# A change to a kernel

A Trainium2 kernel in raw Bass. Each change is traced through the code before it is run; then its result is given, and at the end why.

## The inputs

From the reference program:

~~~python
kernel_name = 'mk_gnn_ffn_d2_gnn_r8_5fb8da'
~~~

The reference program's inputs, by name, type and shape:

~~~text
x: float32 [6250, 256]
src: int32 [100000]
dst: int32 [100000]
L0_gnn_weight: float32 [256, 256]
L0_gnn_attn_l: float32 [4, 64]
L0_gnn_attn_r: float32 [4, 64]
L0_ffn_router_w1: float32 [256, 128]
L0_ffn_router_b1: float32 [128]
L0_ffn_router_w2: float32 [128, 6]
L0_ffn_router_b2: float32 [6]
L0_ffn_expert_w1: float32 [6, 256, 256]
L0_ffn_expert_b1: float32 [6, 256]
L0_ffn_expert_w2: float32 [6, 256, 256]
L0_ffn_expert_b2: float32 [6, 256]
L0_ffn_expert_w3: float32 [6, 256, 256]
L0_ffn_expert_b3: float32 [6, 256]
L1_gnn_W: float32 [256, 256]
L1_gnn_att_src: float32 [4, 64]
L1_gnn_att_dst: float32 [4, 64]
L1_gnn_bias: float32 [256]
L1_ffn_Wg: float32 [256, 8]
L1_ffn_bg: float32 [8]
L1_ffn_W1: float32 [8, 256, 1024]
L1_ffn_b1: float32 [8, 1024]
L1_ffn_W2: float32 [8, 1024, 256]
L1_ffn_b2: float32 [8, 256]
~~~

## The kernel

This version passes the check below. Parts that the changes do not touch are left out, as marked.

~~~python
import concourse.bass as bass
from concourse import mybir
from contextlib import ExitStack
F32 = mybir.dt.float32
I32 = mybir.dt.int32
F32R = mybir.dt.float32r
BF16 = mybir.dt.bfloat16
ALU = mybir.AluOpType
ACT = mybir.ActivationFunctionType
AX = mybir.AxisListType
P = 128
NODES, DIM = 6250, 256
EDGES = 100000
HEADS, CH = 4, 64
TILES = -(-NODES // P)
TAIL = NODES - (TILES - 1) * P
BODY = 7
TRIPS = TILES // BODY
assert TRIPS * BODY == TILES
# ... lines 20 to 25 left out
WIDE = DIM + 1
# ... lines 27 to 49 left out
def freed(eng, sem, n):
    eng.wait_ge(sem, n + 1)
class Chain:
    def __init__(self, eng, sem, base=0):
        self.eng, self.sem, self.base, self.n = eng, sem, base, 0
# ... lines 55 to 59 left out
    def link(self, ins):
        self.mark(ins)
        self.settle()
def gnn_moe(nc, out, x, src, dst, L0_gnn_weight, L0_gnn_attn_l, L0_gnn_attn_r, L0_ffn_router_w1, L0_ffn_router_b1, L0_ffn_router_w2, L0_ffn_router_b2, L0_ffn_expert_w1, L0_ffn_expert_b1, L0_ffn_expert_w2, L0_ffn_expert_b2, L0_ffn_expert_w3, L0_ffn_expert_b3, L1_gnn_W, L1_gnn_att_src, L1_gnn_att_dst, L1_gnn_bias, L1_ffn_Wg, L1_ffn_bg, L1_ffn_W1, L1_ffn_b1, L1_ffn_W2, L1_ffn_b2):
    with ExitStack() as whole:
        K = Shared()
        K.nc = nc
        def tools(stack, tag):
            def sb(name, shape, dt=F32):
                return stack.enter_context(nc.sbuf_tensor(f"{tag}_{name}", shape, dt))
# ... lines 70 to 75 left out
            def sem(name, software=False):
                if software:
                    return whole.enter_context(nc.semaphore(f"{tag}_{name}"))
                if len(used) == len(bank):
                    bank.append(whole.enter_context(nc.semaphore(f"phase{(K.phase - 1) % 2}_{len(bank)}")))
                used.append(bank[len(used)])
                return used[-1]
# ... lines 83 to 86 left out
        K.banks, K.phase, K.used = ([], []), 0, []
        K.clear_last = clear_last
        K.tools = tools
        sb, pb, sem = tools(whole, "g")
        def dram(name, shape, dt=F32):
            return nc.dram_tensor(name, shape, dt, kind="Internal").ap()
        K.T0 = dram("xt_ar", [TILES * P, DIM + 4])
        K.AL = dram("al", [TILES * P, 4])
        K.T1 = dram("h_as", [TILES * P, DIM + 4])
        K.XS = dram("slot_rows", [DUMP + 2 * P, WIDE])
        K.YS = dram("expert_out", [YDUMP + (max(E0, E1) + 1) * MT, DIM])
        K.SRCP = dram("src_padded", [EDGES + SE], I32)
        K.DSTP = dram("dst_padded", [EDGES + SE])
        K.GR = dram("granule_range", [2, NGRAN])
        K.RT = dram("tile_range", [TILES, 2])
        K.X = sb("x", [P, TILES, DIM])
        K.ident = sb("ident", [P, P])
        K.iota = sb("iota", [P, 512])
        K.pid = sb("pid", [P, 1])
        K.valid = sb("valid", [P, 1])
        K.valids = sb("valids", [P, TILES, 1])
        K.dump = sb("dump", [P, TILES, 2])
        K.vneg = sb("vneg", [P, 1])
        K.eps = sb("eps", [P, 1])
        K.tri = sb("tri", [P, P], BF16)
        K.ones = sb("ones", [P, P], BF16)
        K.onesf = sb("onesf", [P, max(TILES, NT)])
        K.POS = sb("slot_of", [P, TILES, 2], I32)
        K.WT = sb("weight_of", [P, TILES, 2])
        K.TE = sb("slot_tiles", [P, NT, 6], I32)
        K.PADS = sb("pads", [P, E1], I32)
        K.LAST = sb("last_pair", [P, 1], I32)
        K.ET = sb("edge_steps", [1, TILES, 3], I32)
        K.AD = sb("as_ad", [P, TILES, 8])
        K.dstI = sb("dst_first", [P, TILES], I32)
        K.srcI = sb("src_first", [P, TILES], I32)
        setup(K, src, dst)
        project(K, "a0", "load", x=x, gat_weights=(L0_gnn_weight, L0_gnn_attn_r, L0_gnn_attn_l))
        project(K, "a1", "attn0", router=(L0_ffn_router_w1, L0_ffn_router_b1, L0_ffn_router_w2, L0_ffn_router_b2))
# ... lines 126 to 132 left out
def setup(K, src, dst):
    nc = K.nc
    with ExitStack() as stack:
        sb, pb, sem = K.tools(stack, "s")
# ... lines 137 to 148 left out
        with nc.Block() as block:
# ... lines 150 to 162 left out
            def _(v):
# ... lines 164 to 168 left out
                ch.mark(nc.vector.memset(K.dstI[:, TILES - 1:TILES], 0))
                ch.mark(nc.vector.memset(K.srcI[:, TILES - 1:TILES], 0))
# ... lines 171 to 189 left out
            def _(sp):
# ... lines 191 to 193 left out
                for t, s in ((K.dstI, dst), (K.srcI, src)):
# ... lines 195 to 215 left out
class EdgeRanges:
    def __init__(self, K, sb, sem):
        self.K = K
# ... lines 219 to 228 left out
        self.ranges_in = sem("ranges_in", software=True)
        self.index_made = sem("index_made")
        self.step = sem("step")
        self.span_out = sem("span_out", software=True)
        self.row_in = sem("row_in", software=True)
    def load(self, gp):
        K = self.K
# ... lines 236 to 240 left out
        K = self.K
# ... lines 242 to 247 left out
        nc, K = self.K.nc, self.K
        lo, hi, idx, first, last, span, cnt, cmp = self.lo, self.hi, self.idx, self.first, self.last, self.span, self.cnt, self.cmp
        ch = Chain(v, self.step)
# ... lines 251 to 268 left out
        nc, K = self.K.nc, self.K
        row, inc = self.row, self.inc
        ch = Chain(v, self.step, 13)
        v.wait_ge(self.row_in, 16)
        ch.link(nc.vector.tensor_tensor_scan(inc[0:1, :], K.onesf[0:1, 0:TILES], row[0:1, :, 1], 0.0, ALU.mult, ALU.add))
        ch.mark(nc.vector.tensor_scalar(K.ET[0:1, :, 0], row[0:1, :, 0], float(GRAN), None, ALU.mult))
        ch.mark(nc.vector.tensor_copy(K.ET[0:1, :, 1], row[0:1, :, 1]))
        ch.mark(nc.vector.tensor_tensor(K.ET[0:1, :, 2], inc[0:1, :], row[0:1, :, 1], ALU.subtract))
def project(K, tag, pre, x=None, gat_weights=None, router=None, gate=None):
    nc = K.nc
    with ExitStack() as stack:
        sb, pb, sem = K.tools(stack, tag)
        routed = not gat_weights
        if pre == "load":
            edges = EdgeRanges(K, sb, sem)
            x_in = sem("x_in", software=True)
        NC = DIM + 8 if gat_weights else (E0 if router else E1)
        stats = sb("stats", [P, BODY, 6])
        mv = sb("mv", [P, BODY, 2])
        std = sb("std", [P, BODY, 1])
        rstd = sb("rstd", [P, BODY, 1])
        yg = sb("yg", [P, BODY, DIM])
        yT = sb("yT", [P, BODY, KC, P])
        og = sb("og", [P, 2 * BODY, NC]) if gat_weights else None
        w = sb("w", [P, KC, R0 if router else NC])
        if gat_weights:
            att = sb("att", [P, 2, DIM])
            prod = sb("prod", [P, 2, DIM])
        else:
            bias = sb("bias", [P, NC])
            E = NC
            Y = sb("Y", [P, TILES, WIDE])
            token = sb("token", [P, TILES])
            pad = sb("pad", [P, 2, SUB, WIDE])
            lg = sb("lg", [P, BODY, E])
            p = sb("p", [P, BODY, E])
            c = [sb(f"c{k}", [P, BODY, E]) for k in range(2)]
            M = [sb(f"M{k}", [P, BODY, E]) for k in range(2)]
            r = sb("r", [P, BODY, 1])
            rev = sb("rev", [P, E])
            region = sb("region", [P, E])
            Mb = sb("Mb", [P, BODY, E], BF16)
            before = sb("before", [P, E], BF16)
            here = sb("here", [P, E])
            rank = sb("rank", [P, BODY, E])
            pos = sb("pos", [P, BODY, 2])
            pr = pb("pr", [P, 512])
        if router:
            w2 = sb("w2", [P, NC])
            rb1 = sb("rb1", [P, 1])
# ... lines 319 to 326 stand in the diff
            tmp = sb("tmp", [P, BODY, CH])
        if pre == "combine":
            rows = sb("rows", [P, 2, BODY, DIM])
        pT = [pb(f"pT{n}", [P, 512]) for n in range(2)]
# ... lines 331 to 337 stand in the diff
        place_chain = sem("place_chain")
        chain = sem("chain")
        exps_done = sem("exps_done")
        z_ready = sem("z_ready")
        stats_ready = sem("stats_ready")
        std_ready = sem("std_ready")
        y_ready = sem("y_ready")
        y_kept = sem("y_kept")
        pT_ready = sem("pT_ready")
        yT_ready = sem("yT_ready")
        pR_ready = sem("pR_ready")
        rh_ready = sem("rh_ready")
        pO_ready = sem("pO_ready")
        o_ready = sem("o_ready")
        stored = sem("stored")
        passed = sem("passed")
        og_free = sem("og_free")
        token_made = sem("token_made")
        consts = sem("consts")
        exp_in = sem("exp_in")
        exp_out = sem("exp_out")
        masks = sem("masks")
# ... lines 360 to 366 stand in the diff
        padded = sem("padded")
        lifts = (rows_used, o_ready, pT_ready, y_kept, pO_ready, yT_ready, rh_ready, og_free)
        if routed:
            cnt = sb("cnt", [P, E])
            kt = sb("kt", [P, MAXT])
            cmp = sb("cmp", [P, E, MAXT])
            nt = sb("nt", [P, E])
            end = sb("end", [P, E])
            skip = sb("skip", [P, E])
            tj = sb("tj", [P, NT])
            cj = sb("cj", [P, NT, E])
            te = sb("te", [P, NT, 6])
            half = sb("half", [P, 1])
            c2 = sb("c2", [P, NT])
            ended = sb("ended", [P, E])
            final = sb("final", [P, 1])
        def tables(ch):
            V = nc.vector
            v = ch.eng
            WT = K.WT
            v.sem_inc(count_in, 1)
            V.tensor_tensor(WT[:, :, 1:2], WT[:, :, 1:2], WT[:, :, 0:1], ALU.subtract).then_inc(exp_in, 1)
            ch.mark(V.tensor_scalar(kt[:, :], K.iota[:, 0:MAXT], float(MT), None, ALU.mult))
            ch.mark(V.tensor_scalar(tj[:, :], K.iota[:, 0:NT], float(MT), None, ALU.mult))
            v.wait_ge(ranks, TRIPS + 1)
            ch.link(V.tensor_copy(cnt[:, :], pr[:, 0:E]))
            V.tensor_tensor(K.PADS[:, 0:E], cnt[:, :], region[:, :], ALU.add).then_inc(ends_ready, 1)
            ch.link(V.tensor_tensor(cmp[:, :, :], cnt[:, :].rearrange("p (e o) -> p e o", o=1).to_broadcast([P, E, MAXT]),
                                    kt[:, :].rearrange("p (o k) -> p o k", o=1).to_broadcast([P, E, MAXT]), ALU.is_gt))
            ch.link(V.tensor_reduce(nt[:, :].rearrange("p (e o) -> p e o", o=1), cmp[:, :, :], AX.X, ALU.add))
            ch.mark(V.tensor_scalar(skip[:, :], nt[:, :], -float(MT), float(CAP), ALU.mult, ALU.add))
            ch.link(V.tensor_tensor_scan(end[:, :], K.onesf[:, 0:E], nt[:, :], 0.0, ALU.mult, ALU.add))
            ch.mark(V.tensor_scalar(c2[:, 1:NT], K.iota[:, 1:NT], 2.0, end[:, E - 1:E], ALU.mult, ALU.is_lt))
            ch.mark(V.tensor_scalar(ended[:, :], end[:, :], end[:, E - 1:E], None, ALU.is_lt))
            ch.link(V.tensor_tensor(cj[:, :, :], end[:, :].rearrange("p (o e) -> p o e", o=1).to_broadcast([P, NT, E]),
                                    K.iota[:, 0:NT].rearrange("p (j o) -> p j o", o=1).to_broadcast([P, NT, E]), ALU.is_le))
            ch.mark(V.tensor_reduce(half[:, :], c2[:, 1:NT], AX.X, ALU.add))
            ch.mark(V.tensor_reduce(final[:, :], ended[:, :], AX.X, ALU.add))
            ch.link(V.tensor_reduce(te[:, :, 0:1], cj[:, :, :], AX.X, ALU.add))
            ch.mark(V.tensor_copy(K.LAST[:, :], half[:, :]))
            ch.link(V.tensor_tensor(cj[:, :, :], cj[:, :, :], skip[:, :].rearrange("p (o e) -> p o e", o=1).to_broadcast([P, NT, E]), ALU.mult))
            ch.mark(V.tensor_scalar(te[:, :, 0], te[:, :, 0], final[:, 0:1], None, ALU.min))
            ch.link(V.tensor_reduce(te[:, :, 1:2], cj[:, :, :], AX.X, ALU.add))
            ch.link(V.tensor_tensor(te[:, :, 1], te[:, :, 1], tj[:, :], ALU.add))
            ch.mark(V.tensor_scalar(te[:, :, 1], te[:, :, 1], float(E * CAP), None, ALU.min))
# ... lines 412 to 419 left out
            v.wait_ge(exp_out, TRIPS + 1 if router else 1)
# ... lines 421 to 424 left out
        def load_results(sp, i):
            freed(sp, rows_used, i * BODY)
            for k in range(2):
                a = i * (BODY * P) + k * NODEROWS
                at = slice(a, a + BODY * P) if isinstance(i, int) else bass.ds(sp.snap(a), BODY * P)
                sp.dma_start(rows[:, k, :, :], K.YS[at, :].rearrange("(t p) d -> p t d", p=P)).then_inc(rows_in, 16)
        def tiles(t, n):
            return slice(t, t + n) if isinstance(t, int) else bass.ds(t, n)
        with nc.Block() as block:
            @block.sync
            def _(sp):
# ... lines 436 to 448 left out
                    wg, bg = gate
                    sp.dma_start(w[:, :, :], wg.rearrange("(k p) n -> p k n", p=P)).then_inc(w_in, 16)
                    sp.dma_start(bias[:, :], bg.partition_broadcast(P)).then_inc(w_in, 16)
                if routed:
                    sp.wait_ge(pad_made, 2)
                    sp.wait_ge(ends_ready, 1)
                    ends = [sp.value_load(K.PADS[0:1, e:e + 1], min_val=0, max_val=BLANK - MT) for e in range(E)]
                    for e, r0 in enumerate([*ends, E * CAP]):
                        at = slice(r0, r0 + MT) if e == E else bass.ds(r0, MT)
                        sp.dma_start(K.XS[at, :].rearrange("(s p) d -> p s d", p=P), pad[:, e % 2, :, :]).then_inc(padded, 16)
                    sp.wait_ge(padded, 16 * (E + 1))
                if gat_weights:
                    if pre == "combine":
                        load_results(sp, 0)
                        load_results(sp, 1)
                    with sp.Fori(0, TRIPS) as i:
                        r0 = sp.snap(i * (BODY * P))
                        if pre == "combine":
                            with sp.If(i < TRIPS - 2):
                                load_results(sp, i + 2)
                        half = sp.snap((i % 2) * BODY)
                        n_st = sp.snap((i + 1) * (32 if pre == "load" else 16))
                        freed(sp, o_ready, i * BODY + BODY)
                        if pre == "load":
                            sp.dma_start(K.T0[bass.ds(r0, BODY * P), :].rearrange("(t p) c -> p t c", p=P),
                                         og[:, bass.ds(half, BODY), 0:DIM + 4]).then_inc(stored, 16)
                            sp.dma_start(K.AL[bass.ds(r0, BODY * P), :].rearrange("(t p) c -> p t c", p=P),
                                         og[:, bass.ds(half, BODY), DIM + 4:DIM + 8]).then_inc(stored, 16)
                        else:
                            sp.dma_start(K.T1[bass.ds(r0, BODY * P), :].rearrange("(t p) c -> p t c", p=P),
                                         og[:, bass.ds(half, BODY), 0:DIM + 4]).then_inc(stored, 16)
                        sp.wait_ge(stored, n_st)
                        sp.sem_inc(passed, 1)
                        with sp.If(i < TRIPS - 1):
                            sp.wait_ge(o_ready, sp.snap(i * BODY + (BODY + 2)))
                            sp.sem_inc(og_free, 1)
                K.clear_last(sp)
            @block.gpsimd
            def _(gp):
                lift(gp, lifts)
                if routed:
                    nc.gpsimd.iota(token[:, :], pattern=[[P, TILES]], base=0, channel_multiplier=1,
                                   allow_small_or_imprecise_dtypes=True).then_inc(token_made, 1)
                    nc.gpsimd.iota(pad[:, :, :, DIM].rearrange("p e s -> p (e s)"), pattern=[[P, 2 * SUB]], base=YDUMP,
                                   channel_multiplier=1, allow_small_or_imprecise_dtypes=True).then_inc(pad_made, 1)
# ... lines 494 to 504 stand in the diff
                    if k == 1:
# ... lines 506 to 512 stand in the diff
                        gp.wait_ge(x_in, i * 16 + 16)
                    load(0, K.X[:, 0:BODY, :], x[0:BODY * P, :])
                    edges.load(gp)
                    with gp.Fori(1, TRIPS - 1) as i:
                        load(i, K.X[:, bass.ds(i * BODY, BODY), :], x[bass.ds(gp.snap(i * (BODY * P)), BODY * P), :])
                    full = (TILES - 1) * P
# ... lines 519 to 535 stand in the diff
                    ch = Chain(v, w_ready)
                    v.wait_ge(w_in, 16 * n_w)
                    for k in range(KC):
                        ch.link(nc.vector.tensor_tensor(prod[:, :, :], att[:, :, :],
                                                        w[:, k:k + 1, 0:DIM].to_broadcast([P, 2, DIM]), ALU.mult))
                        ch.link(nc.vector.tensor_reduce(w[:, k, DIM:DIM + 8],
                                                        prod[:, :, :].rearrange("p n (h c) -> p (n h) c", h=HEADS),
                                                        AX.X, ALU.add))
                if routed:
                    for e in range(2):
                        last = nc.vector.memset(pad[:, e, :, 0:DIM], 0.0)
                    last.then_inc(pad_made, 1)
                    v.wait_ge(token_made, 1)
                    nc.vector.tensor_copy(Y[:, :, DIM], token[:, :]).then_inc(consts, 1)
                    nc.vector.tensor_scalar(rev[:, :], K.iota[:, 0:E], -1.0, float(E), ALU.mult, ALU.add).then_inc(consts, 1)
                    nc.vector.tensor_scalar(region[:, :], K.iota[:, 0:E], float(CAP), None, ALU.mult).then_inc(consts, 1)
                    nc.vector.memset(before[:, :], 0.0).then_inc(consts, 1)
                    v.wait_ge(consts, 4)
                def update(i):
                    t0 = i * BODY
                    per = {None: 0, "load": 0, "attn0": 6 + 2 * BODY, "combine": BODY}[pre] + BODY
                    ch = Chain(v, chain, i * per)
                    if pre == "load":
# ... lines 559 to 567 stand in the diff
                                                ALU.subtract).then_inc(z_ready, 1)
                        v.wait_ge(exps_done, i + 1)
                        ch.link(nc.vector.tensor_reduce(z1[:, :, :], z[:, :, :], AX.X, ALU.add))
                        ch.link(nc.vector.reciprocal(z1[:, :, :], z1[:, :, :]))
                        ch.link(nc.vector.tensor_tensor(z[:, :, :], z[:, :, :], z1[:, :, :].to_broadcast([P, BODY, 4]), ALU.mult))
# ... lines 573 to 579 stand in the diff
                            ch.mark(nc.vector.tensor_reduce(
                                tmp[:, j, :].rearrange("p (c o) -> p c o", o=1),
                                mix[:, j, :].rearrange("p (h c) -> p c h", h=HEADS), AX.X, ALU.add))
                        ch.settle()
                        for j in range(BODY):
                            Xt = K.X[:, tiles(t0 + j, 1), :].rearrange("p o (h c) -> p (o h) c", h=HEADS)
                            nc.vector.tensor_tensor(Xt, Xt, tmp[:, j:j + 1, :].to_broadcast([P, HEADS, CH]),
                                                    ALU.add).then_inc(rows_used, 1)
                        freed(v, rows_used, i * BODY + BODY)
                        v.sem_inc(passed, 1)
                    if pre == "combine":
                        v.wait_ge(rows_in, i * 32 + 32)
                        for j in range(BODY):
                            Xt = K.X[:, tiles(t0 + j, 1), :].rearrange("p o d -> p (o d)")
                            Wt = K.WT[:, tiles(t0 + j, 1), :].rearrange("p o d -> p (o d)")
                            ch.mark(nc.vector.scalar_tensor_tensor(Xt, rows[:, 0, j, :], Wt[:, 0:1], Xt, ALU.mult, ALU.add))
                        ch.settle()
                        for j in range(BODY):
                            Xt = K.X[:, tiles(t0 + j, 1), :].rearrange("p o d -> p (o d)")
                            Wt = K.WT[:, tiles(t0 + j, 1), :].rearrange("p o d -> p (o d)")
                            nc.vector.scalar_tensor_tensor(Xt, rows[:, 1, j, :], Wt[:, 1:2], Xt,
                                                           ALU.mult, ALU.add).then_inc(rows_used, 1)
                        freed(v, rows_used, i * BODY + BODY)
                        v.sem_inc(passed, 1)
                    for j in range(BODY):
                        ch.mark(nc.vector.bn_stats(stats[:, j, :], K.X[:, tiles(t0 + j, 1), :].rearrange("p o d -> p (o d)")))
                    ch.settle()
                    v.sem_inc(passed, 1)
                    for j in range(BODY):
                        last = nc.vector.bn_aggr(mv[:, j, :], stats[:, j, :])
                    last.then_inc(stats_ready, 1)
                    assert ch.n == per
                def norm(i):
                    t0 = i * BODY
                    v.wait_ge(std_ready, i + 1)
                    nc.vector.reciprocal(rstd[:, :, :], std[:, :, :]).then_inc(rstd_ready, 1)
                    v.wait_ge(rstd_ready, i + 1)
                    freed(v, pT_ready, i * BODY)
                    if routed:
                        freed(v, y_kept, i * BODY)
                    for j in range(BODY):
                        nc.vector.tensor_scalar(yg[:, j, :], K.X[:, tiles(t0 + j, 1), :].rearrange("p o d -> p (o d)"),
                                                mv[:, j, 0:1], rstd[:, j, :], ALU.subtract, ALU.mult).then_inc(y_ready, 1)
                placing = 21 + (4 if router else 0)
                def place(i):
                    V = nc.vector
                    t0 = i * BODY
                    ch = Chain(v, place_chain, i * placing)
                    freed(v, pO_ready, i + 1)
                    V.tensor_tensor(lg[:, :, :], pO[0][:, 0:BODY * E].rearrange("p (t e) -> p t e", e=E),
                                    bias[:, :].rearrange("p (o e) -> p o e", o=1).to_broadcast([P, BODY, E]), ALU.add).then_inc(o_ready, 1)
                    freed(v, o_ready, i + 1)
                    te = [P, BODY, E]
                    def of_expert(ap):
                        return ap[:, :].rearrange("p (o e) -> p o e", o=1).to_broadcast(te)
                    val = lg
                    if router:
                        ch.link(V.tensor_reduce(r[:, :, :], lg[:, :, :], AX.X, ALU.max))
                        V.tensor_tensor(p[:, :, :], lg[:, :, :], r[:, :, :].to_broadcast(te), ALU.subtract).then_inc(exp_in, 1)
                        v.wait_ge(exp_out, i + 1)
                        ch.link(V.tensor_reduce(r[:, :, :], p[:, :, :], AX.X, ALU.add))
                        ch.link(V.reciprocal(r[:, :, :], r[:, :, :]))
                        ch.link(V.tensor_tensor(p[:, :, :], p[:, :, :], r[:, :, :].to_broadcast(te), ALU.mult))
                        val = p
                    for k in range(2):
                        top = K.WT[:, tiles(t0, BODY), k:k + 1]
                        ch.link(V.tensor_reduce(top, val[:, :, :], AX.X, ALU.max))
                        ch.link(V.tensor_tensor(c[0][:, :, :], val[:, :, :], top.to_broadcast(te), ALU.is_equal))
                        ch.link(V.tensor_tensor(c[0][:, :, :], c[0][:, :, :], of_expert(rev), ALU.mult))
                        ch.link(V.tensor_reduce(r[:, :, :], c[0][:, :, :], AX.X, ALU.max))
                        ch.link(V.tensor_tensor(M[k][:, :, :], c[0][:, :, :], r[:, :, :].to_broadcast(te), ALU.is_equal))
                        if k == 0:
                            ch.link(V.scalar_tensor_tensor(val[:, :, :], M[0][:, :, :], -HUGE, val[:, :, :], ALU.mult, ALU.add))
                    for k in range(2):
                        ch.mark(V.tensor_tensor(M[k][:, :, :], M[k][:, :, :], K.valids[:, tiles(t0, BODY), :].to_broadcast(te), ALU.mult))
                    ch.settle()
                    V.tensor_tensor(Mb[:, :, :], M[0][:, :, :], M[1][:, :, :], ALU.add).then_inc(masks, 1)
                    v.wait_ge(ranks, i + 1)
                    ch.link(V.tensor_tensor(rank[:, :, :], pr[:, 0:BODY * E].rearrange("p (t e) -> p t e", e=E), of_expert(region), ALU.add))
                    ch.mark(V.tensor_reduce(here[:, :].rearrange("p (e o) -> p e o", o=1), Mb[:, :, :].rearrange("p t e -> p e t"), AX.X, ALU.add))
                    for k in range(2):
                        ch.mark(V.tensor_tensor(c[k][:, :, :], M[k][:, :, :], rank[:, :, :], ALU.mult))
                    ch.settle()
                    ch.mark(V.tensor_tensor(before[:, :], before[:, :], here[:, :], ALU.add))
                    for k in range(2):
                        ch.mark(V.tensor_reduce(pos[:, :, k:k + 1], c[k][:, :, :], AX.X, ALU.add))
# ... lines 666 to 676 stand in the diff
                    if not isinstance(i, int) or i + 1 < TRIPS:
                        norm(i + 1)
                    if routed:
                        place(i)
                    if not isinstance(i, int) or i + 2 < TRIPS:
                        update(i + 2)
                update(0)
                norm(0)
                update(1)
# ... lines 686 to 701 stand in the diff
                    if pre == "attn0":
                        act.wait_ge(z_ready, i + 1)
                        nc.scalar.activation(z[:, :, :], z[:, :, :], ACT.Exp).then_inc(exps_done, 1)
                    act.wait_ge(stats_ready, i + 1)
                    nc.scalar.activation(std[:, :, :], mv[:, :, 1:2], ACT.Sqrt, bias=K.eps[:, 0:1]).then_inc(std_ready, 1)
                deviations(0)
                with act.Fori(0, TRIPS) as i:
                    t0 = i * BODY
                    half = act.snap((i % 2) * BODY) if gat_weights else None
                    def take(j):
                        if gat_weights:
                            if j == 0:
                                with act.If(i > 1):
                                    act.wait_ge(og_free, i)
                                    act.sem_inc(passed, 1)
                            freed(act, pO_ready, i * BODY + j + 1)
                            if pre != "load":
                                nc.scalar.activation(K.AD[:, bass.ds(t0 + j, 1), :].rearrange("p o d -> p (o d)"),
                                                     pO[j % 2][:, DIM:DIM + 8], ACT.Copy)
                            nc.scalar.activation(og[:, bass.ds(half + j, 1), :].rearrange("p o d -> p (o d)"), pO[j % 2][:, 0:NC], ACT.Copy).then_inc(o_ready, 1)
                    def hidden(j):
                        act.wait_ge(pR_ready, i * BODY + j + 1)
                        nc.scalar.activation(rhT[:, j, :], pR[j % 2][:, 0:P], ACT.Relu, bias=rb1[:, 0:1]).then_inc(rh_ready, 1)
                    freed(act, pO_ready, i if routed else i * BODY)
                    for j in range(BODY):
                        freed(act, pT_ready, i * BODY + j + 1)
                        nc.scalar.activation(yT[:, j, :, :].rearrange("p k m -> p (k m)"), pT[j % 2][:, 0:KC * P],
                                             ACT.Copy).then_inc(yT_ready, 1)
                        if not gat_weights:
                            nc.scalar.activation(Y[:, bass.ds(t0 + j, 1), 0:DIM].rearrange("p o d -> p (o d)"), yg[:, j, :],
                                                 ACT.Copy).then_inc(y_kept, 1)
                        if router:
                            if j:
                                hidden(j - 1)
                        elif j and gat_weights:
                            take(j - 1)
                        if j == BODY - 2:
                            with act.If(i < TRIPS - 1):
                                deviations(i + 1)
                    if router:
                        hidden(BODY - 1)
                        act.wait_ge(exp_in, i + 1)
                        nc.scalar.activation(p[:, :, :], p[:, :, :], ACT.Exp).then_inc(exp_out, 1)
                    elif gat_weights:
                        take(BODY - 1)
                if routed:
                    act.wait_ge(exp_in, TRIPS + 1 if router else 1)
                    nc.scalar.activation(K.WT[:, :, 1:2], K.WT[:, :, 1:2], ACT.Exp).then_inc(exp_out, 1)
            @block.tensor
            def _(pe):
# ... lines 752 to 757 left out
                def outputs(i, j, left, right, n):
# ... lines 759 to 763 left out
                    for k in range(n):
                        last = nc.tensor.matmul(out, left(k), right(k), start=(k == 0), stop=(k == n - 1))
# ... lines 766 to 789 left out
                def trip(i):
                    for j in range(BODY + 2):
                        if j < BODY:
                            transpose(i, j)
                        if 1 <= j <= BODY:
                            multiply(i, j - 1)
                        if router and j >= 2:
                            second(i, j - 2)
                        if routed and j == 2 and not isinstance(i, int):
                            count(i - 1)
# ... lines 800 to 803 left out
                trip(0)
                with pe.Fori(1, TRIPS) as i:
                    trip(i)
                if routed:
                    count(TRIPS - 1)
                if routed:
                    pe.wait_ge(count_in, 1)
                    nc.tensor.matmul(pr[:, 0:E], K.ones[:, :], before[:, :], start=True, stop=True).then_inc(ranks, 1)
def experts(K, tag, E, wa, ba, H, func, wm, bm, wl, bl):
# ... lines 813 to 815 left out
    with ExitStack() as stack:
        sb, pb, sem = K.tools(stack, tag)
# ... lines 818 to 832 left out
        to = [sb(f"to{b}", [P, SUB], I32) for b in range(2)]
# ... lines 834 to 861 left out
        sent = [sem(f"sent{b}", software=True) for b in range(2)]
# ... lines 863 to 866 left out
        def field(eng, j, c, top):
            at = slice(j, j + 1) if isinstance(j, int) else bass.ds(j, 1)
# ... lines 869 to 871 left out
        with nc.Block() as block:
            @block.gpsimd
            def _(gp):
# ... lines 875 to 889 left out
                with gp.Fori(0, gp.snap(last_pair(gp) + 1)) as i:
                    for b in range(2):
                        freed(gp, o_ready, (i * 2 + b + 1) * SUB)
                        gp.sem_inc(passed, 1)
                        for s in range(SUB):
                            gp.indirect_dma_start(K.YS, bass.IndirectOffsetOnAxis(ap=to[b][:, s:s + 1], axis=0),
                                                  ob[b][:, s, :], None).then_inc(sent[b], 16)
                        with gp.If(field(gp, i * 2 + b + 2, 2, 1) > 0):
                            split_last(i + 1, b)
                        if b == 1:
                            for c in range(2):
                                gp.wait_ge(sent[c], i * (16 * SUB) + 16 * SUB)
                                gp.sem_inc(ob_free[c], 1)
            @block.sync
            def _(sp):
# ... lines 905 to 911 left out
                def load(to, in_sem, src, row, rows):
                    sp.dma_start(to[:, :, :], src[bass.ds(row, rows), :].rearrange("(k p) h -> p k h", p=P)).then_inc(in_sem, 16)
                def rows(i, b):
                    r0 = field(sp, i * 2 + b, 1, BLANK)
                    if not isinstance(i, int) or i > 0:
                        freed(sp, pX_ready[b], i)
                        freed(sp, to_ready, i * 2 + b - 1)
                    sp.dma_start(xs[b][:, :, :], K.XS[bass.ds(r0, MT), :].rearrange("(s p) d -> p s d", p=P)).then_inc(x_in[b], 16)
                def weights(i, b):
# ... lines 921 to 924 left out
                    with sp.If(field(sp, i * 2 + b, 4, 1) > 0):
# ... lines 926 to 932 left out
                        sp.dma_start(rawB[:, :], bl_r[bass.ds(ra, DIM)].partition_broadcast(P)).then_inc(wl_in, 16)
                weights(0, 0)
                last = last_pair(sp)
                rows(0, 0)
                rows(0, 1)
                weights(0, 1)
                with sp.Fori(1, sp.snap(last + 1)) as i:
                    for b in range(2):
                        rows(i, b)
# ... lines 942 to 944 left out
            def _(pe):
                def transpose(i, b):
                    pe.wait_ge(x_in[b], i * 16 + 16)
                    if not isinstance(i, int):
# ... lines 949 to 953 left out
                def product(out, left, right, start, stop):
                    if not parted:
                        return nc.tensor.matmul(out, left[0], right[0], start=start, stop=stop)
                    nc.tensor.matmul(out, left[0], right[0], start=start, stop=False)
                    nc.tensor.matmul(out, left[0], right[1], start=False, stop=False)
                    return nc.tensor.matmul(out, left[1], right[0], start=False, stop=stop)
# ... lines 960 to 994 left out
                with pe.Fori(0, last) as i:
# ... lines 996 to 1010 left out
            def _(act):
                act.wait_ge(biases_in, 16 * n_b)
                with act.Fori(0, act.snap(last_pair(act) + 1)) as i:
                    for b in range(2):
                        e = field(act, i * 2 + b, 0, E - 1)
                        freed(act, tile_done[b], i)
                        for u in range(units):
                            freed(act, pH_ready, (i * 2 + b) * units + u + 1)
                            dst, bias, c = (hT, BA, u) if u < HC else (mT, BM, u - HC)
                            at = bias[:, bass.ds(e * HC + c, 1)]
# ... lines 1021 to 1025 left out
            def _(v):
                V = nc.vector
                def x_out(i, b):
                    freed(v, pX_ready[b], i + 1)
                    if not isinstance(i, int) or b:
# ... lines 1031 to 1051 left out
                def low(i, b, following):
                    i2, b2 = (i, 1) if b == 0 else (i + 1, 0)
                    if following:
# ... lines 1055 to 1059 left out
                        if not isinstance(i2, int):
# ... lines 1061 to 1076 left out
                def keep_to(i, b):
                    if not isinstance(i, int):
# ... lines 1079 to 1101 left out
                with v.Fori(0, last) as i:
# ... lines 1103 to 1110 left out
def attention(K, bias_in):
    nc = K.nc
    J = range(len(CHUNKS))
    with ExitStack() as stack:
        sb, pb, sem = K.tools(stack, "at")
        gm = sb("gm", [P, HEADS])
        gt = sb("gt", [P, HEADS])
        adm = sb("adm", [P, TILES, 8])
        exs = sb("exs", [P, TILES, HEADS])
# ... lines 1120 to 1123 left out
        with nc.Block() as block:
            @block.vector
            def _(v):
# ... lines 1127 to 1135 left out
                ch.link(V.tensor_tensor(adm[:, :, 4:8], ADs, gt[:, :].rearrange("p (o h) -> p o h", o=1).to_broadcast([P, TILES, HEADS]), ALU.add))
# ... lines 1137 to 1142 left out
            def _(gp):
                gp.wait_ge(gm_ready, 1)
                nc.gpsimd.partition_all_reduce(gt[:, :], gm[:, :], P, bass.bass_isa.ReduceOp.max).then_inc(gm_all, 1)
# ... lines 1146 to 1151 left out
        G = [sb(f"G{j}", [P, CHUNKS[j], DIM + 4]) for j in J]
        OH = [sb(f"OH{j}", [P, CHUNKS[j], P]) for j in J]
        OT = [sb(f"OT{j}", [P, CHUNKS[j], P]) for j in J]
        Z = [sb(f"Z{j}", [P, CHUNKS[j], HEADS]) for j in J]
# ... lines 1156 to 1160 left out
        rec = sb("rec", [P, HEADS])
# ... lines 1162 to 1171 left out
        gathered = [sem(f"gathered{j}", software=True) for j in J]
# ... lines 1173 to 1189 left out
        def tile_steps(eng, t):
            at = slice(t, t + 1) if isinstance(t, int) else bass.ds(t, 1)
# ... lines 1192 to 1194 left out
        with nc.Block() as block:
            @block.sync
            def _(sp):
                sp.dma_start(bias[:, :], bias_in.partition_broadcast(P)).then_inc(bias_ld, 16)
                with sp.Fori(0, TILES) as t:
                    n, s0 = tile_steps(sp, t)
                    base = sp.value_load(K.ET[0:1, bass.ds(t, 1), 0:1].rearrange("o a b -> o (a b)"), min_val=0, max_val=EDGES - GRAN)
                    r0 = sp.snap(t * P)
                    freed(sp, own_used, t)
                    sp.dma_start(own[:, :], K.T1[bass.ds(r0, P), :]).then_inc(own_in, 16)
                    with sp.Fori(0, n) as g:
# ... lines 1206 to 1209 left out
                        for j in J:
                            ne = CHUNKS[j] * P
                            freed(sp, scored[j], s)
                            sp.dma_start(idx[j][:, :], K.SRCP[bass.ds(at[j], ne)].rearrange("(p c) -> p c", p=P)).then_inc(src_in[j], 16)
                            freed(sp, onehots[j], s)
                            sp.dma_start(dcol[j][:, :], K.DSTP[bass.ds(at[j], ne)].rearrange("(p c) -> p c", p=P)).then_inc(dst_in[j], 16)
                K.clear_last(sp)
            @block.gpsimd
            def _(gp):
                lift(gp, lifts)
                n, s0 = tile_steps(gp, TILES - 1)
                with gp.Fori(0, gp.snap(s0 + n)) as s:
                    for j in J:
# ... lines 1223 to 1225 left out
                        for c in range(CHUNKS[j]):
                            gp.indirect_dma_start(G[j][:, c, :], None, K.T1,
                                                  bass.IndirectOffsetOnAxis(ap=idx[j][:, c:c + 1], axis=0)).then_inc(gathered[j], 16)
            @block.vector
            def _(v):
# ... lines 1231 to 1238 left out
                def scores(ch, s, j):
                    c = CHUNKS[j]
                    v.wait_ge(gathered[j], s * (16 * c) + 16 * c)
# ... lines 1242 to 1247 left out
                def weigh(s, j):
                    c = CHUNKS[j]
                    v.wait_ge(ex_ready, s * NJ + j + 1)
                    rows = G[j][:, :, 0:DIM].rearrange("p c (h k) -> p c h k", h=HEADS)
                    ex = pEx[j][:, 0:4 * c].rearrange("p (c h o) -> p c h o", h=HEADS, o=1).to_broadcast([P, c, HEADS, CH])
                    V.tensor_tensor(rows, rows, ex, ALU.mult).then_inc(msg_ready, 1)
# ... lines 1254 to 1268 left out
                def finalize(ch, t):
                    ch.link(V.tensor_scalar(rec[:, :], ACC[:, DIM:DIM + 4], 1e-30, None, ALU.add))
                    ch.link(V.reciprocal(rec[:, :], rec[:, :]))
                    ch.link(V.tensor_tensor(res[:, :].rearrange("p (h k) -> p h k", h=HEADS),
                                            ACC[:, 0:DIM].rearrange("p (h k) -> p h k", h=HEADS),
                                            rec[:, :].rearrange("p (h o) -> p h o", o=1).to_broadcast([P, HEADS, CH]), ALU.mult))
                    ch.link(V.tensor_tensor(res[:, :], res[:, :], bias[:, :], ALU.add))
                    Xt = K.X[:, bass.ds(t, 1), :].rearrange("p o d -> p (o d)")
                    ch.mark(V.scalar_tensor_tensor(Xt, res[:, :], 0.0, Xt, ALU.max, ALU.add))
                def tile(t, before):
# ... lines 1279 to 1281 left out
                    V.tensor_copy(cur[:, :], adm[:, bass.ds(t, 1), :].rearrange("p o k -> p (o k)")).then_inc(cur_ready, 1)
                    ch.settle()
                    first_group(ch, s0)
                    if not isinstance(t, int):
                        absorb(s0)
                        finalize(ch, t - 1)
                    ex_t = exs[:, bass.ds(t, 1), :].rearrange("p o h -> p (o h)")
                    v.wait_ge(own_in, t * 16 + 16)
                    V.tensor_tensor(ACC[:, 0:DIM].rearrange("p (h k) -> p h k", h=HEADS),
                                    own[:, 0:DIM].rearrange("p (h k) -> p h k", h=HEADS),
                                    ex_t.rearrange("p (h o) -> p h o", o=1).to_broadcast([P, HEADS, CH]), ALU.mult).then_inc(own_used, 1)
# ... lines 1293 to 1295 left out
                    assert ch.n == START + STEP + (0 if isinstance(t, int) else END)
                    with v.If(n > 1):
                        with v.Fori(1, n) as g:
# ... lines 1299 to 1308 left out
                with v.Fori(1, TILES) as t:
# ... lines 1310 to 1316 left out
            def _(act):
# ... lines 1318 to 1322 left out
                def exps(s, j):
                    freed(act, scored[j], s + 1)
                    nc.scalar.activation(G[j][:, :, DIM:DIM + 4], Z[j][:, :, :], ACT.Exp)
                    nc.scalar.activation(pEx[j][:, 0:4 * CHUNKS[j]].rearrange("p (c h) -> p c h", h=HEADS), Z[j][:, :, :],
                                         ACT.Exp).then_inc(ex_ready, 1)
                n, s0 = tile_steps(act, TILES - 1)
                with act.Fori(0, act.snap(s0 + n)) as s:
# ... lines 1330 to 1336 left out
            def _(pe):
# ... lines 1338 to 1356 left out
                with pe.Fori(0, TILES) as t:
# ... lines 1358 to 1360 left out
                    with pe.Fori(0, n) as g:
# ... lines 1362 to 1372 left out
def finish(K, out):
    nc = K.nc
    with ExitStack() as stack:
        sb, pb, sem = K.tools(stack, "f")
        rows = [sb(f"rows{k}", [P, BODY, DIM]) for k in range(4)]
# ... lines 1378 to 1381 left out
        with nc.Block() as block:
            @block.scalar
            def _(act):
                for i in range(TRIPS):
# ... lines 1386 to 1388 left out
                    for k in range(2):
                        a = k * NODEROWS + i * BODY * P
                        act.dma_start(rows[2 * b + k][:, :, :],
                                      K.YS[a:a + BODY * P, :].rearrange("(t p) d -> p t d", p=P)).then_inc(rows_in[b], 16)
            @block.vector
            def _(v):
                for i in range(TRIPS):
                    b = i % 2
                    v.wait_ge(rows_in[b], 32 * (i // 2 + 1))
                    for k in range(2):
                        if k:
                            v.wait_ge(half, (i + 1) * BODY)
                        for j in range(BODY):
                            t = i * BODY + j
                            nc.vector.scalar_tensor_tensor(K.X[:, t, :], rows[2 * b + k][:, j, :], K.WT[:, t, k:k + 1], K.X[:, t, :],
                                                           ALU.mult, ALU.add).then_inc(done if k else half, 1)
            @block.sync
            def _(sp):
                for i in range(TRIPS):
# ... lines 1408 to 1411 left out
                sp.wait_ge(stored, 16 * (TRIPS + 1))
# ... lines 1413 to 1432 left out
~~~

## The check

Each version is built for the chip and then run in the instruction-level simulator with its race detector on. The run must end, and the outputs must be finite and agree with the reference within bounds. A version can fail by a data race, a semaphore race, a deadlock, NaN or inf, wrong values, a read of memory that it has not written, or a refusal by the build. The simulator fills memory that was never written with NaN and refuses most reads of bytes that still belong to an earlier tile. The race detector takes semaphore waits and drains, with what follows from them, as order. Queue order serves between TensorE's matmuls and transposes, except in the row-tile case below; on another engine it does not order a compute instruction's write after an earlier compute instruction's read, whatever the distance. It also counts as data races, when nothing orders them, two engines on one PSUM bank and 32-partition quadrant, reads included; two matmuls from different row tiles of one tiling mode into one bank and quadrant; and two Pool instructions in which different Q7 cores both read or both write the same 16 partitions, the cores being counted from each operand's start partition. A wait on an engine's compute instruction covers its earlier compute instructions. Most reads of SBUF or PSUM bytes last written under another tensor's name are refused, padding included.

## Change 1, to the kernel above

~~~diff
--- before.py
+++ after.py
@@ -319,8 +319,8 @@
             rhT = sb("rhT", [P, BODY, P])
             pR = [pb(f"pR{n}", [P, 512]) for n in range(2)]
         if pre == "attn0":
-            rows = sb("rows", [P, BODY, DIM + 4])
-            left = sb("left", [P, BODY, 4])
+            rows = sb("rows", [P, TILES, DIM + 4])
+            left = sb("left", [P, TILES, 4])
             z = sb("z", [P, BODY, 4])
             z1 = sb("z1", [P, BODY, 1])
             mix = sb("mix", [P, BODY, DIM])
@@ -331,7 +331,7 @@
         pO = [pb(f"pO{n}", [P, 512]) for n in range(2)]
         w_in = sem("w_in")
         w_ready = sem("w_ready")
-        gathered = [sem(f"gathered{j}", software=True) for j in range(BODY)] if pre == "attn0" else None
+        gathered = [sem(f"gathered{i}", software=True) for i in range(TRIPS)] if pre == "attn0" else None
         rows_in = sem("rows_in")
         rows_used = sem("rows_used")
         rstd_ready = sem("rstd_ready")
@@ -360,7 +360,7 @@
         ranks = sem("ranks")
         slots_ready = sem("slots_ready")
         moved = sem("moved")
-        sent = [sem(f"sent{k}", software=True) for k in range(2)] if routed else None
+        sent = [sem(f"sent{i}", software=True) for i in range(TRIPS + 1)] if routed else None
         count_in = sem("count_in")
         pad_made = sem("pad_made")
         ends_ready = sem("ends_ready")
@@ -494,11 +494,10 @@
                 def gather(i):
                     for j in range(BODY):
                         t = i * BODY + j
-                        freed(gp, rows_used, max(0, t - BODY + 1))
-                        gp.indirect_dma_start(rows[:, j, :], None, K.T0,
-                                              bass.IndirectOffsetOnAxis(ap=K.dstI[:, t:t + 1], axis=0)).then_inc(gathered[j], 16)
-                        gp.indirect_dma_start(left[:, j, :], None, K.AL,
-                                              bass.IndirectOffsetOnAxis(ap=K.srcI[:, t:t + 1], axis=0)).then_inc(gathered[j], 16)
+                        gp.indirect_dma_start(rows[:, t, :], None, K.T0,
+                                              bass.IndirectOffsetOnAxis(ap=K.dstI[:, t:t + 1], axis=0)).then_inc(gathered[i], 16)
+                        gp.indirect_dma_start(left[:, t, :], None, K.AL,
+                                              bass.IndirectOffsetOnAxis(ap=K.srcI[:, t:t + 1], axis=0)).then_inc(gathered[i], 16)
                 def scatter(i, k):
                     gp.wait_ge(slots_ready, i + 1)
                     freed(gp, y_kept, (i + 1) * BODY)
@@ -506,7 +505,7 @@
                         gp.wait_ge(moved, i + 1)
                     for t in range(i * BODY, (i + 1) * BODY):
                         gp.indirect_dma_start(K.XS, bass.IndirectOffsetOnAxis(ap=K.POS[:, t, k:k + 1], axis=0),
-                                              Y[:, t, :], None).then_inc(sent[k], 16)
+                                              Y[:, t, :], None).then_inc(sent[i if k == 0 else TRIPS], 16)
                 if pre == "load":
                     def load(i, to, rows):
                         gp.dma_start(to, rows.rearrange("(t p) d -> p t d", p=P)).then_inc(x_in, 16)
@@ -519,17 +518,14 @@
                     load(TRIPS - 1, K.X[:, (TRIPS - 1) * BODY:TILES - 1, :], x[(TRIPS - 1) * BODY * P:full, :])
                     gp.dma_start(K.X[0:TAIL, TILES - 1, :], x[full:NODES, :]).then_inc(x_in, 16)
                     edges.turn(gp)
-                late = 2 if pre == "attn0" else 0
-                for i in range(TRIPS + late + 1):
-                    if pre == "attn0" and i < TRIPS:
+                if pre == "attn0":
+                    for i in range(TRIPS):
                         gather(i)
-                    if routed and 0 <= i - late < TRIPS:
-                        scatter(i - late, 0)
-                    if routed and 0 <= i - late - 1 < TRIPS:
-                        scatter(i - late - 1, 1)
                 if routed:
                     for k in range(2):
-                        gp.wait_ge(sent[k], 16 * TILES)
+                        for i in range(TRIPS):
+                            scatter(i, k)
+                    gp.wait_ge(sent[TRIPS], 16 * TILES)
             @block.vector
             def _(v):
                 if gat_weights:
@@ -559,9 +555,8 @@
                         v.wait_ge(x_in, i * 16 + (32 if isinstance(i, int) and i == TRIPS - 1 else 16))
                         v.sem_inc(passed, 1)
                     if pre == "attn0":
-                        for j in range(BODY):
-                            v.wait_ge(gathered[j], i * 32 + 32)
-                        ch.link(nc.vector.tensor_tensor(z[:, :, :], left[:, :, :], rows[:, :, DIM:DIM + 4], ALU.add))
+                        v.wait_ge(gathered[i], 32 * BODY)
+                        ch.link(nc.vector.tensor_tensor(z[:, :, :], left[:, tiles(t0, BODY), :], rows[:, tiles(t0, BODY), DIM:DIM + 4], ALU.add))
                         ch.link(nc.vector.scalar_tensor_tensor(z[:, :, :], z[:, :, :], 0.01, z[:, :, :], ALU.mult, ALU.max))
                         ch.link(nc.vector.tensor_reduce(z1[:, :, :], z[:, :, :], AX.X, ALU.max))
                         nc.vector.tensor_tensor(z[:, :, :], z[:, :, :], z1[:, :, :].to_broadcast([P, BODY, 4]),
@@ -573,7 +568,7 @@
                         for j in range(BODY):
                             ch.mark(nc.vector.tensor_tensor(
                                 mix[:, j, :].rearrange("p (h c) -> p h c", h=HEADS),
-                                rows[:, j, 0:DIM].rearrange("p (h c) -> p h c", h=HEADS),
+                                rows[:, tiles(t0 + j, 1), 0:DIM].rearrange("p o (h c) -> p (o h) c", h=HEADS),
                                 z[:, j, :].rearrange("p (h o) -> p h o", o=1).to_broadcast([P, HEADS, CH]), ALU.mult))
                         ch.settle()
                         for j in range(BODY):
@@ -666,11 +661,9 @@
                     ch.settle()
                     ch.link(V.tensor_tensor(pos[:, :, :], pos[:, :, :], K.dump[:, tiles(t0, BODY), :], ALU.add))
                     assert ch.n == placing, ch.n
-                    if not isinstance(i, int) or i > 0:
-                        move(i - 1, t0 - BODY)
                     V.tensor_copy(K.POS[:, tiles(t0, BODY), :], pos[:, :, :]).then_inc(slots_ready, 1)
                 def move(i, t0):
-                    v.wait_ge(sent[0], i * (16 * BODY) + 16 * BODY)
+                    v.wait_ge(sent[i], 16 * BODY)
                     nc.vector.tensor_scalar(Y[:, tiles(t0, BODY), DIM:DIM + 1].rearrange("p t o -> p (t o)"), token[:, tiles(t0, BODY)],
                                             float(NODEROWS), None, ALU.add).then_inc(moved, 1)
                 def trip(i):
@@ -686,16 +679,21 @@
                 trip(0)
                 if pre == "load":
                     edges.spans(v)
-                with v.Fori(1, TRIPS - 3) as i:
-                    trip(i)
+                if pre == "attn0":
+                    for i in range(1, TRIPS - 3):
+                        trip(i)
+                else:
+                    with v.Fori(1, TRIPS - 3) as i:
+                        trip(i)
                 trip(TRIPS - 3)
                 trip(TRIPS - 2)
                 trip(TRIPS - 1)
                 if pre == "load":
                     edges.table(v)
                 if routed:
+                    for i in range(TRIPS):
+                        move(i, i * BODY)
                     tables(Chain(v, place_chain, TRIPS * placing))
-                    move(TRIPS - 1, (TRIPS - 1) * BODY)
             @block.scalar
             def _(act):
                 def deviations(i):
~~~

### Trace

1. Hunks in diff order.
   - SBUF `rows` goes from [P,7,260] to [P,49,260], and `left` from [P,7,4] to [P,49,4].
   - `gathered` is now one semaphore per trip (7) instead of one per j (7).
   - `sent` goes from 2 to TRIPS+1 = 8 semaphores in each routed phase.
   - `gather` loses its `freed(gp, rows_used, ...)` and writes slot t, signalling `gathered[i]`.
   - `scatter` signals `sent[i]` for k=0 and `sent[7]` for k=1.
   - The Pool order becomes all gathers, all k=0 scatters, all k=1 scatters, then one wait.
   - `update` waits `gathered[i]` at 32*BODY and reads slices of `left` and `rows`; the mix operand gains an `o` dim.
   - `place` no longer calls `move`, and `move` waits `sent[i]`.
   - The vector trips 1..3 are unrolled for attn0; the moves all stand before `tables`.

2. Space. `rows` grows from 7280 to 50960 bytes per partition and `left` from 112 to 784, so about 44.4 KB more. The visible large tensors in this phase:
   - `K.X` 50176, `Y` 49*257*4 = 50372, `rows` 50960
   - `yg` 7168, `yT` 7168, `mix` 7168
   - `rhT` 3584, `K.iota` 2048, `tmp` 1792, `K.AD` 1568

   These come to about 182 KB (decimal). `pad`, `TE`, `cj`, `cmp` and small tensors depend on SUB, NT, E and MAXT, and `w` on KC and R0, whose lines are left out. With ordinary values (pad about 8 KB, the rest roughly 14 KB) the sum is near 204 KB, against about 208 KiB usable by the Trainium skill's SBUF page. No excess is shown, though the exact total cannot be formed.

3. Semaphores. `gathered` stays at 7. `sent` adds 6 in each routed phase, and software ones are never recycled, so two routed phases add 12. Project lists about 35 hardware semaphores, held in two recycled banks. With the software ones the printed lines suggest under 200, of the 256 on the core, of which some are reserved.

4. Does dropping `rows_used` in `gather` let a DMA overwrite unread rows? Trip 0 writes slots 0..6, trip 3 writes 21..27, trip 6 writes 42..48. With BODY*TRIPS = 49 = TILES every slot is written exactly once. There is no reuse, so nothing is left for the removed wait to protect. `rows_used` is still lifted by Pool and incremented by Vector, and its remaining reader `freed(v, rows_used, i * BODY + BODY)` sees the same counts.

5. Gather completion. Each trip issues 7 pairs, each DMA adding 16: 14*16 = 224, and `32 * BODY` = 224. Could a partial mix of increments satisfy the wait? Only these 14 DMAs touch `gathered[i]`, and 224 is their full sum, so all have landed. The index columns `dstI` and `srcI` and the tensors T0 and AL come from earlier phases.

6. `gathered[i]` is a Python list. Does `update` ever get a register index in attn0? Calls are update(0), update(1), then trips 0; 1,2,3; 4,5,6. Trip i calls update(i+2) only while i+2 < 7, so indices are 2..6, all ints. For the gate phase the Fori remains, but neither `gathered[i]` nor `move` is executed inside it now. `move` runs from the Python loop. Good in both forms.

7. Operand shapes. `left[:, 7 slots, :]` and `rows[:, 7 slots, 256:260]` are both [P,7,4], matching `z`. The mix source is `rows[:, tiles(t0+j,1), 0:DIM]` rearranged `p o (h c) -> p (o h) c`. Here `o` steps 260 while four heads span 256: can (o h) merge? `o` has size 1. The passing `Y[:, bass.ds(t0 + j, 1), 0:DIM].rearrange("p o d -> p (o d)")` merges a size-1 dim of step 257 with 256 elements, the same situation. The result is [P,4,64], equal to the other operands.

8. Chains. attn0 `per` = 6+14+7 = 27: links are z add, max, reduce, sum, reciprocal, mult (6), then mix 7, tmp 7, stats 7. The count is unchanged, and the bases i*27 run continuously when unrolled. `place` keeps its marks, since `move` never used the chain.

9. Pool progress, router phase. After 98 gathers it runs scatter(0,0)..scatter(6,0), waiting `slots_ready` at 1..7 and `y_kept` at 8..50. Do these increments depend on any k=1 scatter? Vector `place` needs pO, ranks and exp_out; `norm` needs y_kept from ScalarE. None waits on `sent` or `moved`. The 49 copies plus the lift give y_kept 50. Thus all k=0 scatters are issued without a loop.

10. Moves. After trip 6 Vector runs move(0): `sent[0]` reaches 7*16 = 112, equal to `16 * BODY`. move(3) needs sent[3] = 112 and move(6) sent[6] = 112, all issued in step 9. Pool then gets `moved` 1..7 for scatter(i,1). `tables` follows and waits on PE and ScalarE only, so no cycle appears.

11. Does `move(i)` write Y's column DIM while a DMA reads it? scatter(i,0) is the only earlier reader of those seven rows, and the full 112 has arrived. scatter(i,1) reads them after `moved` >= i+1. ScalarE's writes are columns 0..255 and are covered by `y_kept`. A later k=0 scatter of another trip reads different rows of Y, so the batch reordering does not mix token ids.

12. XS writes. k=0 and k=1 scatters use their own POS columns; slot ranks for the two choices differ, and the dump space has 2*P rows. The exact filling of `K.dump` is left out, but the diff does not change its values.

13. The removed `move` inside `place` stood between the final pos link and the POS copy. Is the `pos` read by that copy ordered before place(i+1) rewrites it? place(i+1) has many links on later Vector instructions before its `pos` reduction, and a wait on a later instruction covers the copy.

14. End of Pool. Formerly both `sent` totals were waited for. Now only `sent[7]` >= 16*49 = 784 remains, the full k=1 total. The k=0 completions are inherited: move(i) waits sent[i], increments `moved`, and Pool waited that before each scatter(i,1), up to i=6. XS is complete before the block ends.

15. `tables` after the moves: its WT and PADS uses touch neither Y nor token. Place_chain base 7*placing still matches, since moves signal only `moved`. PE's final count reads `before`, whose last write is covered by the last pos link of place(6).

16. Weighing. No ordering fault, short count or cycle was found. The riskiest new access is the move's write to Y column DIM beside the batched scatters, closed by `v.wait_ge(sent[i], 16 * BODY)`. The residual risk is the SBUF total of the attn0 phase with its hidden constants. The forecast is that the version passes.

Verdict before the run: it passes the check (chance of passing: 85 in 100).

### Result

The version passed the check. It also gave the right result on a Trainium2 chip.

## Why change 1 passed

A near version failed with a semaphore race:

~~~text
SemaphoreRace: DVE (I-2478) waits for semaphore $177 a1_sent0 >= 112, which can be met by Pool (I-1293) (incremented it to 16), Pool (I-1296) (incremented it to 32), Pool (I-1299) (incremented it to 48), Pool (I-1302) (incremented it to 64), Pool (I-1305) (incremented it to 80), Pool (I-1308) (incremented it to 96), Pool (I-1311) (incremented it to 112) and also by Pool (I-1408) (incremented it to 576), Pool (I-1411) (incremented it to 592), Pool (I-1414) (incremented it to 608), Pool (I-1417) (incremented it to 624), Pool (I-1420) (incremented it to 640), Pool (I-1423) (incremented it to 656), Pool (I-1426) (incremented it to 672): on hardware the wait may pass after either.
~~~

From that version to this one:

~~~diff
--- before.py
+++ after.py
@@ -361,5 +361,5 @@
         slots_ready = sem("slots_ready")
         moved = sem("moved")
-        sent = [sem(f"sent{k}", software=True) for k in range(2)] if routed else None
+        sent = [sem(f"sent{i}", software=True) for i in range(TRIPS + 1)] if routed else None
         count_in = sem("count_in")
         pad_made = sem("pad_made")
@@ -506,5 +506,5 @@
                     for t in range(i * BODY, (i + 1) * BODY):
                         gp.indirect_dma_start(K.XS, bass.IndirectOffsetOnAxis(ap=K.POS[:, t, k:k + 1], axis=0),
-                                              Y[:, t, :], None).then_inc(sent[k], 16)
+                                              Y[:, t, :], None).then_inc(sent[i if k == 0 else TRIPS], 16)
                 if pre == "load":
                     def load(i, to, rows):
@@ -526,6 +526,5 @@
                         for i in range(TRIPS):
                             scatter(i, k)
-                    for k in range(2):
-                        gp.wait_ge(sent[k], 16 * TILES)
+                    gp.wait_ge(sent[TRIPS], 16 * TILES)
             @block.vector
             def _(v):
@@ -665,5 +664,5 @@
                     V.tensor_copy(K.POS[:, tiles(t0, BODY), :], pos[:, :, :]).then_inc(slots_ready, 1)
                 def move(i, t0):
-                    v.wait_ge(sent[0], i * (16 * BODY) + 16 * BODY)
+                    v.wait_ge(sent[i], 16 * BODY)
                     nc.vector.tensor_scalar(Y[:, tiles(t0, BODY), DIM:DIM + 1].rearrange("p t o -> p (t o)"), token[:, tiles(t0, BODY)],
                                             float(NODEROWS), None, ALU.add).then_inc(moved, 1)
~~~

The place most easily broken is the wait in `move(i)`, which guards the rewrite of `Y[:, ..., DIM]` while scatter(i,0) may still read it. All seven k=0 scatters are now issued without waiting for any move, so DMAs of several trips can be in flight together. With one shared `sent[0]`, a count of 112 can be filled by completions of later scatters. The near version's message shows this: the DVE wait for `a1_sent0 >= 112` can be met by the Pool increments 16 to 112 and also by those to 576 through 672, which are later scatters' DMAs.

The passing version gives each trip its own semaphore, `.then_inc(sent[i if k == 0 else TRIPS], 16)`, and waits `v.wait_ge(sent[i], 16 * BODY)`: 7 DMAs of 16 make 112, the full sum, so all seven have landed. This is the Trainium skill's DMA rule that two DMAs in flight sharing one semaphore can fill each other's count.

`gathered[i]` follows the same rule with 14 DMAs and 224. At the end, `sent[TRIPS]` reaches 784 = 16*49, its full sum, and the k=0 completions follow through `moved`. `rows` and `left` need no reuse wait, since each of the 49 slots is written once.

The trace in hindsight. Steps 5 and 10 decided it: each wait equals the full sum of its own semaphore. Step 14 carried the k=0 completions to the end of the block.

Step 12's "the dump space has 2*P rows" fits `K.XS`, which has `DUMP + 2 * P` rows, if the dump starts at row `DUMP`; the definition of `DUMP` is left out, so the printed code does not prove it. Step 6's "trips 0; 1,2,3; 4,5,6" recounts correctly with TRIPS = 7.

Step 2 used guessed sizes for `pad` and the small tensors, and step 3 guessed the semaphore total; the pass settles both doubts. Step 12 left `K.dump` open, and the correct result on the chip settles that for these inputs.

To carry over. When a change lets DMAs of several trips be in flight together, check that each intermediate wait on their semaphore equals the full sum of its increments, or that every increment it does not count is ordered after the wait or after the increments it counted; otherwise later completions can fill the count, and a semaphore for each trip, waited to its full sum, is a cure.
